# A change to a kernel

A Trainium2 kernel in raw Bass. Each change is traced through the code before it is run; then its result is given, and at the end why.

## The inputs

From the reference program:

~~~python
kernel_name = 'mk_prb_d1_jaxref_r8_8f3465'
~~~

The reference program's inputs, by name, type and shape:

~~~text
L0_attn_x: float32 [4, 512, 128]
L0_attn_g1: float32 [128]
L0_attn_b1: float32 [128]
L0_attn_Wqkv_a: float32 [128, 384]
L0_attn_bqkv_a: float32 [384]
L0_attn_Wp_a: float32 [128, 128]
L0_attn_bp_a: float32 [128]
L0_attn_Wqkv_s: float32 [128, 384]
L0_attn_bqkv_s: float32 [384]
L0_attn_Wo_s: float32 [128, 128]
L0_attn_bo_s: float32 [128]
L0_attn_Wo: float32 [128, 128]
L0_attn_bo: float32 [128]
L0_attn_gm: float32 [128]
L0_attn_bm: float32 [128]
L0_attn_W1: float32 [128, 512]
L0_attn_b1m: float32 [512]
L0_attn_W2: float32 [512, 128]
L0_attn_b2m: float32 [128]
L0_ffn_weight: float32 [128, 128]
L0_ffn_bias: float32 [128]
~~~

## The kernel

This version passes the check below. Parts that the changes do not touch are left out, as marked.

~~~python
from contextlib import ExitStack
import concourse.bass as bass
from concourse import mybir
P = 128
H = 16
E = 8
C = 128
VW = 32
NPROD = 6
KROWS = NPROD * E
CROWS = 3
KPAD = 96
NEG = -1e30
LN_EPS = 1e-5
DEN_EPS = 1e-6
ELU_SHIFT = 1e-4
FP8_MAX = 448.0
AMAX_MIN = 1e-12
FP8_MIN_NORMAL = 2.0 ** -6
FP8_ROUND = 1.5 * 2.0 ** 20
EXPONENT_BITS = 0x7F800000
ALU = mybir.AluOpType
ACT = mybir.ActivationFunctionType
# ... lines 24 to 27 left out
AX_X = mybir.AxisListType.X
QA, KA, QS, KS = range(4)
def attention_block_kernel(nc, x, g1, b1, Wqkv_a, bqkv_a, Wp_a, bp_a, Wqkv_s, bqkv_s, Wo_s, bo_s,
                           Wo, bo, gm, bm, W1, b1m, W2, b2m, ffn_w, ffn_b, out):
    B, L, D = x.shape
    N = L // C
    F = W1.shape[1]
    FC = F // P
    SCALE = float(E) ** -0.5
    assert D == P and H * E == D and B % 2 == 0
    RUNS = [(0, 3), (3, 2), (5, 1)]
    QUERIES = (QA, QS)
    SOFT = [(0, 0, 8), (0, 8, 8)] + [(m, 4 * g, 4) for m in range(1, N) for g in range(4)]
    NT = len(SOFT)
    LAST_TILE = {m: max(i for i, t in enumerate(SOFT) if t[0] == m) for m in range(N)}
    PREP_LINEAR = ["xTa", "xTb", f"p{KS}", f"p{QS}"]
    PREP_REST = [f"p{QA}", f"p{KA}", "vs", "kn"]
    LINEAR = ["l1nat", "l0T", "cTa", "l2nat", "l1T", "l3nat", "l2T", "l3T", "cTb"]
    MISC = {
# ... lines 47 to 51 left out
    SLOT = {stage: {name: i for i, name in enumerate(names)} for stage, names in MISC.items()}
    M_START, M_LOOP, M_END = len(MISC["start"]), len(MISC["loop"]), len(MISC["end"])
    M_ALL = M_START + (B - 1) * M_LOOP + M_END
    assert M_START % 2 == M_LOOP % 2 == M_END % 2 == 0
    PA = 4
    N_LIN = 2 * N
    SC_ORDER = [("lin", i) for i in range(PA)]
# ... lines 59 to 61 left out
    SC_SLOT = {use: i for i, use in enumerate(SC_ORDER)}
    NSC = len(SC_ORDER)
    assert NSC % 2 == 0
    N_ACC = 2 * N
    LAG = 3
    DVE_MASKS = (5, 8, 11)
    KEEP = 3e38
    with ExitStack() as ctx:
        def sb(name, shape, dt=F32):
            return ctx.enter_context(nc.sbuf_tensor(name, shape, dt))
        def sem(name):
            return ctx.enter_context(nc.semaphore(name))
# ... lines 74 to 94 left out
        xn_all = sb("xn_all", [P, B, N, P])
        xh_all = sb("xh_all", [P, B, N, P])
# ... lines 97 to 100 left out
        mv = sb("mv", [P, B * N, 2])
        var = sb("var", [P, B * N])
        sd = sb("sd", [P, B * N])
        rs = sb("rs", [P, B * N])
# ... lines 105 to 116 left out
        parts = [sb(f"parts{i}", [P, 3, L], BF16) for i in range(4)]
        rest = sb("rest", [P, 4, L])
# ... lines 119 to 134 left out
        oT = sb("oT", [P, 2, L])
        x1_all = xh_all
        c_rest = rest[0:H, 0, :]
        wp = pa_all[:, 2, 0:2 * P].rearrange("p (a d) -> p a d", a=2)
        wpT = pa_all[:, 2, 2 * P:4 * P].rearrange("p (a d) -> p a d", a=2)
# ... lines 140 to 148 left out
        o_sb = k_lin
        q_e = rest
        sc = [ctx.enter_context(nc.psum_tensor(f"sc{i}", [P, 1024], F32)) for i in range(2)]
        acc = [ctx.enter_context(nc.psum_tensor(f"acc{i}", [P, 512], F32)) for i in range(2)]
        misc = [ctx.enter_context(nc.psum_tensor(f"misc{i}", [P, 512], F32)) for i in range(2)]
# ... lines 154 to 162 left out
        sd_ready = sem("sd_ready")
        shift_ready = sem("shift_ready")
        xh_ready = sem("xh_ready")
        bias_ready = sem("bias_ready")
        pre_ready = sem("pre_ready")
        pre_full = sem("pre_full")
        amax_ready = sem("amax_ready")
        quantised = sem("quantised")
        xh_loaded = sem("xh_loaded")
        misc_full = sem("misc_full")
        sc_full = sem("sc_full")
        acc_full = sem("acc_full")
        c_ready = sem("c_ready")
        c_copied = sem("c_copied")
        xh_rest_ready = sem("xh_rest_ready")
        rs_ready = sem("rs_ready")
        xn_rest_ready = sem("xn_rest_ready")
        min_ready = sem("min_ready")
        exp_ready = sem("exp_ready")
        phi_ready = sem("phi_ready")
        state_ready = sem("state_ready")
        pa_used = sem("pa_used")
        tiles_taken = sem("tiles_taken")
        loads_begun = sem("loads_begun")
        lin_masked = sem("lin_masked")
        masked = sem("masked")
        dve_masked = sem("dve_masked")
# ... lines 190 to 195 left out
        misc_drained = [sem("misc_drained0"), sem("misc_drained1")]
        sc_drained = [sem("sc_drained0"), sem("sc_drained1")]
        acc_drained = [sem("acc_drained0"), sem("acc_drained1")]
        parts_ready = [sem(f"parts_ready{i}") for i in range(4)]
        scratch_written = [sem(f"scratch_written{i}") for i in range(4)]
        stacked = [sem(f"stacked{i}") for i in range(4)]
        scratch = [nc.dram_tensor(f"scratch{i}", (3, E, H, L), BF16, kind="Internal").ap() for i in range(4)]
# ... lines 203 to 207 left out
        early = [
            (w_cols[:, KS, :], Wqkv_s[:, P:2 * P]), (w_cols[:, QS, :], Wqkv_s[:, 0:P]),
            (w_nat[:, P:2 * P], Wqkv_s[:, 2 * P:3 * P]), (w_nat[:, 2 * P:3 * P], Wqkv_s[:, P:2 * P]),
            (w_cols[:, QA, :], Wqkv_a[:, 0:P]), (w_cols[:, KA, :], Wqkv_a[:, P:2 * P]),
            (w_nat[:, 0:P], Wqkv_a[:, 2 * P:3 * P]),
            (b_nat[:, P:2 * P], bqkv_s[2 * P:3 * P].partition_broadcast(P)),
# ... lines 214 to 224 left out
        EARLY_ALL = 16 * (len(early) + len(early_cols))
        LATE_ALL = 16 * (len(late) + len(late_cols))
        PRE_FULL = 4
        SC_MLP = 1 + B * (NSC // 2) + 2
        CONST_EARLY = 5
        CONST_ALL = 11
        class Use:
            def __init__(self, stage, b, name):
# ... lines 233 to 235 left out
                self.bank = misc[slot % 2]
                self.drained = misc_drained[slot % 2]
                if stage == "loop":
                    self.count_full = b * M_LOOP + (before + slot + 1)
                    self.count_open = b * (M_LOOP // 2) + (before // 2 + slot // 2)
                else:
                    self.count_full = before + slot + 1
                    self.count_open = before // 2 + slot // 2
                self.count_drained = self.count_open + 1
        def wait_misc_full(eng, it, name):
            eng.wait_ge(misc_full, Use(*it, name).count_full)
        def wait_misc_drained(eng, it, name):
            use = Use(*it, name)
            eng.wait_ge(use.drained, use.count_drained)
        def sc_of(use):
            return sc[SC_SLOT[use] % 2]
        def wait_sc_full(eng, b, use):
            eng.wait_ge(sc_full, b * NSC + SC_SLOT[use] + 1)
        def wait_sc_drained(eng, b, use):
            u = SC_SLOT[use]
            eng.wait_ge(sc_drained[u % 2], b * (NSC // 2) + u // 2 + 2)
        def unit(u):
            return f"{'ls'[u // N]}{u % N}"
        def apart(eng):
            eng.wait_ge(const_ready, 1)
        block = ctx.enter_context(nc.Block())
        @block.sync
        def _(sp):
            sp.dma_start(xn_all[:, 0, :, :], x_dram[0]).then_inc(x_loaded[0], 16)
            for dst, src in early:
                sp.dma_start(dst, src).then_inc(early_loaded, 16)
            for b in range(1, B):
                sp.dma_start(xn_all[:, b, :, :], x_dram[b]).then_inc(x_loaded[b], 16)
            for dst, src in late:
                sp.dma_start(dst, src).then_inc(late_loaded, 16)
            for dst, src in late_cols:
                sp.dma_start(dst, src.rearrange("(k p) -> p k", p=P), allow_slow_non_contiguous=True)\
                  .then_inc(late_loaded, 16)
            def load_tokens(b):
                sp.wait_ge(xh_rest_ready, 1)
                sp.wait_ge(xh_ready, 2)
                sp.dma_start(xh[:, :, :], xh_all[:, b, :, :]).then_inc(xh_loaded, 16)
            def write_parts(i, b, first=False):
                apart(sp)
                sp.wait_ge(parts_ready[i], b + 1)
                if b is not 0:
                    sp.sem_inc(loads_begun, 1)
                    sp.wait_ge(stacked[i], 16 * len(RUNS) * b)
                for part in range(3):
                    sp.dma_start(scratch[i][part].rearrange("e h t -> h e t"), parts[i][:, part, :])\
                      .then_inc(scratch_written[i], 16)
            def load_stack(i, b):
                apart(sp)
                sp.wait_ge(scratch_written[i], 16 * 3 * (b + 1))
                for run, (g, n) in enumerate(RUNS):
                    if i in QUERIES:
                        src = scratch[i][run:run + 1].rearrange("a e h t -> a e (h t)").to_broadcast([n, E, H * L])
                    else:
                        src = scratch[i][0:n].rearrange("a e h t -> (a e) (h t)")
                    sp.dma_start(stack[i][g * E:(g + n) * E, :, :].rearrange("r h t -> r (h t)"), src)\
                      .then_inc(stacked[i], 16)
            def load_maxima(b, half):
                apart(sp)
                sp.wait_ge(c_ready, 2 * b + half + 1)
                tokens = slice(half * L // 2, (half + 1) * L // 2)
                for r in range(CROWS):
                    sp.dma_start(stack[QA][KPAD + r:KPAD + r + 1, :, tokens], c_parts[:, r, tokens])\
                      .then_inc(c_stacked[half], 16)
            sp.wait_ge(stacks_cleared, 4)
            for pair in ((KS, QS), (QA, KA)):
                for i in pair:
                    write_parts(i, 0, first=True)
# ... lines 308 to 310 left out
            with sp.Fori(0, B - 1) as b:
                load_tokens(b + 1)
                for i in (QA, KA):
                    load_stack(i, b)
                load_maxima(b, 0)
                write_parts(KS, b + 1)
                load_maxima(b, 1)
                write_parts(QS, b + 1)
                apart(sp)
                wait_sc_full(sp, b, ("lin", N_LIN - 1))
                sp.sem_inc(loads_begun, 1)
# ... lines 322 to 346 left out
        def _(pool):
# ... lines 348 to 353 left out
            for tile, value in small:
                pool.memset(tile[tuple(slice(None) for _ in tile.shape)], value).then_inc(const_set, 1)
            for i, word in ((KS, 0), (QS, 0), (QA, 0), (KA, 0x3F803F80)):
                pool.memset(stack[i][:, :, :].rearrange("p h t -> p (h t)").bitcast(U32), word)\
                    .then_inc(stacks_cleared, 1)
# ... lines 359 to 372 left out
                .then_inc(const_ready, 1)
            pool.affine_select(out=mask_win[:, :, 1, :], in_=mask_win[:, :, 1, :], pattern=[[0, 2], [-1, C]],
                               compare_op=ALU.is_ge, fill=NEG, base=0, channel_multiplier=1)\
                .then_inc(const_ready, 1)
            pool.affine_select(out=mask_first[:, :, :], in_=mask_first[:, :, :], pattern=[[0, 4], [-1, C]],
                               compare_op=ALU.is_ge, fill=NEG, base=0, channel_multiplier=1)\
                .then_inc(const_ready, 1)
            pool.affine_select(out=window[:, 0, :], in_=window[:, 0, :], pattern=[[-1, C]],
                               compare_op=ALU.is_gt, fill=0.0, base=0, channel_multiplier=1).then_inc(const_ready, 1)
            pool.affine_select(out=window[:, 1, :], in_=window[:, 1, :], pattern=[[1, C]],
                               compare_op=ALU.is_ge, fill=0.0, base=0, channel_multiplier=-1)\
                .then_inc(const_ready, 1)
            pool.wait_ge(rs_ready, 1)
            for t in range(2 * N, B * N):
                x_t = xn_all[:, t // N, t % N, :]
                ins = pool.tensor_scalar(x_t, x_t, mv[:, t, 0:1], rs[:, t:t + 1], ALU.subtract, ALU.mult)
            ins.then_inc(xn_rest_ready, 1)
            pool.wait_ge(late_loaded, LATE_ALL)
            pool.tensor_tensor(b_out[:, :], b_out2[:, 0, :], b_out2[:, 1, :], ALU.add).then_inc(const_ready, 1)
            def masks(b, by_dve):
                for t in range(N_LIN):
                    wait_sc_drained(pool, b, ("lin", t))
                    pool.sem_inc(tiles_taken, 1)
                    p = pa[t % PA].rearrange("p (h r) -> p h r", r=C)
                    pool.affine_select(out=p, in_=p, pattern=[[0, 8], [1, C]], compare_op=ALU.is_ge,
                                       fill=0.0, base=0, channel_multiplier=-1).then_inc(lin_masked, 1)
                for i, (m, h0, nh) in enumerate(SOFT):
                    if i in by_dve:
                        continue
                    wait_sc_drained(pool, b, ("exp", i))
                    pool.sem_inc(tiles_taken, 1)
                    k = (N_LIN + i) % PA
                    if m == 0:
                        p = pa[k].rearrange("p (h r) -> p h r", r=C)
                        pool.affine_select(out=p, in_=p, pattern=[[0, nh], [1, C]], compare_op=ALU.is_ge,
                                           fill=0.0, base=0, channel_multiplier=-1).then_inc(masked, 1)
                    else:
                        p = pa[k].rearrange("p (h w r) -> p h w r", w=2, r=C)
                        pool.affine_select(out=p[:, :, 0, :], in_=p[:, :, 0, :], pattern=[[0, nh], [-1, C]],
                                           compare_op=ALU.is_gt, fill=0.0, base=0, channel_multiplier=1)
                        pool.affine_select(out=p[:, :, 1, :], in_=p[:, :, 1, :], pattern=[[0, nh], [1, C]],
                                           compare_op=ALU.is_ge, fill=0.0, base=0, channel_multiplier=-1)\
                            .then_inc(masked, 1)
            with pool.Fori(0, B - 1) as b:
                masks(b, DVE_MASKS)
            masks(B - 1, ())
            with pool.Fori(0, B) as b:
                pool.wait_ge(x_again, 16 * (b + 1))
                pool.tensor_tensor(r3.rearrange("p (n d) -> p n d", d=P), r3.rearrange("p (n d) -> p n d", d=P),
                                   b_out[:, :].rearrange("p (a d) -> p a d", a=1).to_broadcast([P, N, P]),
                                   ALU.add).then_inc(resid_ready, 1)
                pool.wait_ge(resid_ready, b + 1)
                pool.wait_ge(sc_drained[1], SC_MLP + b + 1)
                pool.tensor_tensor(o_sb[:, :], r2, r3, ALU.add).then_inc(out_ready, 1)
        @block.scalar
        def _(act):
            for dst, src in early_cols:
                act.dma_start(dst, src.rearrange("(k p) -> p k", p=P), allow_slow_non_contiguous=True)\
                   .then_inc(early_loaded, 16)
            def root(j, first, last):
                tokens = slice(first * N, last * N)
                act.wait_ge(var_ready, j)
                nc.scalar.activation(sd[:, tokens], var[:, tokens], ACT.Sqrt).then_inc(sd_ready, 1)
            def second_norm(j, first, last):
                act.wait_ge(shift_ready, j)
                for b in range(first, last):
                    for n in range(N):
                        t = b * N + n
                        dst = xh_all[:, b, n, :] if b else xh[:, n, :]
                        ins = nc.scalar.activation(dst, xn_all[:, b, n, :], ACT.Identity,
                                                   scale=rs[:, t:t + 1], bias=shift[:, t:t + 1])
                    ins.then_inc(xh_ready, 1)
            def drain(it, name, dst, src, func=ACT.Copy, **kw):
                use = Use(*it, name)
                act.wait_ge(misc_full, use.count_full)
                nc.scalar.activation(dst, use.bank[src], func, **kw).then_inc(use.drained, 1)
            def turned(it, k):
                half = L // 2
                drain(it, ("xTa", "xTb")[k], xT[:, k * half:(k + 1) * half], (slice(None), slice(0, half)),
                      ACT.Identity, scale=cols[:, 4:5], bias=cols[:, 5:6])
            def project(it, b, i):
                if it[0] != "start":
                    act.wait_ge(parts_ready[i], b)
                drain(it, f"p{i}", f[:, i, :], (slice(None), slice(None)), ACT.Identity,
                      scale=SCALE if i in (QA, QS) else 1.0, bias=gb[:, i:i + 1])
            def exp_min(b, c):
                j = (1, 0, 2)[c]
                act.wait_ge(min_ready, 3 * b + c + 1)
                nc.scalar.activation(phi[:, j, :], phi[:, j, :], ACT.Exp).then_inc(exp_ready, 1)
            def copy_lin(b, t):
                wait_sc_full(act, b, ("lin", t))
                if t >= PA:
                    act.wait_ge(acc_full, b * N + (t - PA) // 2 + 1)
                nc.scalar.activation(pa[t % PA], sc_of(("lin", t))[:, :], ACT.Copy)\
                    .then_inc(sc_drained[SC_SLOT["lin", t] % 2], 1)
            def save_acc(it, b, u):
                if u < N:
                    act.wait_ge(acc_full, b * N + u + 1)
                else:
                    act.wait_ge(pa_used, b * NT + LAST_TILE[u - N] + 1)
                if u >= 2:
                    wait_misc_full(act, it, unit(u - 2) + "nat")
                nc.scalar.activation(acc_s[u % 2][:, :], acc[u % 2][:, :], ACT.Copy)\
                    .then_inc(acc_drained[u % 2], 1)
            def save_T(it, u):
                kind, n = u // N, u % N
                drain(it, unit(u) + "T", oT[:, kind, n * C:(n + 1) * C], (slice(None), slice(0, C)))
            def copy_maxima(it, half):
                use = Use(*it, ("cTa", "cTb")[half])
                act.wait_ge(misc_full, use.count_full)
                sem_done = c_copied if it[0] == "end" and half else use.drained
                nc.scalar.activation(c_f[:, half * L // 2:(half + 1) * L // 2], use.bank[0:H, 0:L // 2], ACT.Copy)\
                    .then_inc(sem_done, 1)
            def attend(it, b):
                more = it[0] == "loop"
                for t in range(PA):
                    copy_lin(b, t)
                    if more and t in (1, 3):
                        turned(it, t // 2)
                copy_lin(b, 4)
                if more:
                    project(it, b + 1, KS)
                copy_lin(b, 5)
                save_acc(it, b, 0)
                if more:
                    exp_min(b + 1, 0)
                copy_lin(b, 6)
                save_acc(it, b, 1)
                copy_lin(b, 7)
                save_acc(it, b, 2)
                if more:
                    project(it, b + 1, QS)
                save_acc(it, b, 3)
                save_T(it, 0)
                copy_maxima(it, 0)
                for n in range(1, N):
                    save_T(it, n)
                copy_maxima(it, 1)
                for i in range(NT + 8):
                    if more and i in (1, 5):
                        exp_min(b + 1, 1 + i // 5)
                    if i < NT:
                        wait_sc_full(act, b, ("exp", i))
                        if i < PA:
                            act.wait_ge(acc_full, b * N + (N_LIN - PA + i) // 2 + 1)
                        else:
                            act.wait_ge(pa_used, b * NT + i - PA + 1)
                        nc.scalar.activation(pa[(N_LIN + i) % PA], sc_of(("exp", i))[:, :], ACT.Exp)\
                            .then_inc(sc_drained[SC_SLOT["exp", i] % 2], 1)
                    if more and i in (0, 1):
                        project(it, b + 1, (QA, KA)[i])
                    for m in range(N):
                        if i == LAST_TILE[m] + LAG + 1:
                            save_acc(it, b, N + m)
                        if i == LAST_TILE[m] + LAG + 5:
                            save_T(it, N + m)
                    if not more and i == LAST_TILE[N - 1] + LAG + 2:
                        root(5, 0, B - 1)
            root(1, 0, 1)
            root(2, 0, 1)
            second_norm(1, 0, 1)
            act.wait_ge(early_loaded, EARLY_ALL)
            act.wait_ge(bias_ready, 2)
            start = ("start", 0)
            turned(start, 0)
            turned(start, 1)
            project(start, 0, KS)
            project(start, 0, QS)
            root(3, 1, B)
            project(start, 0, QA)
            project(start, 0, KA)
            for c in range(2):
                exp_min(0, c)
            act.wait_ge(pre_full, 2)
            for k in range(2):
                nc.scalar.activation(wpT[:, k, :], sc[k][:, 0:P], ACT.Copy).then_inc(sc_drained[k], 1)
            exp_min(0, 2)
            act.wait_ge(pre_full, 4)
            for k in range(2):
                nc.scalar.activation(w_mix[:, k, :], acc[k][:, 0:P], ACT.Copy).then_inc(acc_drained[k], 1)
            root(4, 1, B)
            second_norm(2, 1, 2)
            with act.Fori(0, B - 1) as b:
                attend(("loop", b), b)
            attend(("end", B - 1), B - 1)
            root(6, B - 1, B)
            def turned_quantised(t):
                act.wait_ge(pre_full, PRE_FULL + t + 1)
                width = P if t == 1 else L
                first = max(t - 1, 0) * L
                dst = wqT[:, :] if t == 1 else xqT_all[:, first:first + L]
                nc.scalar.activation(dst, sc[t % 2][:, 0:width // 2].bitcast(BF16), ACT.Copy)\
                    .then_inc(sc_drained[t % 2], 1)
            def gelus(b):
                act.wait_ge(sc_full, NSC * B + b)
                for k in range(FC):
                    act.wait_ge(misc_full, M_ALL + 6 * b + 2 + k)
                    nc.scalar.activation(hid[:, k, :], misc[(1 + k) % 2][:, :], ACT.Gelu, bias=b1c[:, k:k + 1])\
                        .then_inc(misc_drained[(1 + k) % 2], 1)
            for t in range(B):
                turned_quantised(t)
            with act.Fori(0, B - 1) as b:
                gelus(b)
            turned_quantised(B)
            gelus(B - 1)
        @block.vector
        def _(dve):
            done = [0]
            base = [0]
            def step(ins):
                done[0] += 1
                ins.then_inc(dve_step, 1)
                dve.wait_ge(dve_step, base[0] + done[0])
            def rsqrt(tokens, j):
                nc.vector.tensor_scalar(var[:, tokens], mv[:, tokens, 1], LN_EPS, None, ALU.add).then_inc(var_ready, 1)
                rsqrt_end(tokens, j)
            def rsqrt_end(tokens, j):
                ve, root, r, t = var[:, tokens], sd[:, tokens], rs[:, tokens], rt[:, tokens]
                dve.wait_ge(sd_ready, j)
                step(nc.vector.reciprocal(r, root))
                step(nc.vector.tensor_tensor(t, r, r, ALU.mult))
                step(nc.vector.tensor_tensor(t, t, ve, ALU.mult))
                step(nc.vector.tensor_scalar(t, t, -0.5, 1.5, ALU.mult, ALU.add))
                step(nc.vector.tensor_tensor(r, r, t, ALU.mult))
            def norm(j, k, first, last):
                tokens = slice(first * N, last * N)
                for t in range(first * N, last * N):
                    if k == 0 and t % N == 0:
                        dve.wait_ge(x_loaded[t // N], 16)
                    if k == 1 and t == 2 * N:
                        dve.wait_ge(xn_rest_ready, 1)
                    ins = nc.vector.bn_stats(st_all[:, t // N, t % N, :], xn_all[:, t // N, t % N, :])
                step(ins)
                for t in range(first * N, last * N):
                    ins = nc.vector.bn_aggr(mv[:, t, :], st_all[:, t // N, t % N, :])
                step(ins)
                rsqrt(tokens, j)
                if k == 0:
                    if last == B:
                        dve.sem_inc(rs_ready, 1)
                    for t in range(first * N, min(last, 2) * N):
                        x_t = xn_all[:, t // N, t % N, :]
                        ins = nc.vector.tensor_scalar(x_t, x_t, mv[:, t, 0:1], rs[:, t:t + 1],
                                                      ALU.subtract, ALU.mult)
                    step(ins)
                else:
                    nc.vector.scalar_tensor_tensor(out=shift[:, tokens], in0=mv[:, tokens, 0], scalar=-1.0,
                                                   in1=rs[:, tokens], op0=ALU.mult, op1=ALU.mult)\
                        .then_inc(shift_ready, 1)
            def add_rows(it, name, v, o):
                use = Use(*it, name)
                dve.wait_ge(misc_full, use.count_full)
                row = b_nat[:, o:o + P].rearrange("p (h e) -> p h e", e=E)
                for n in range(N):
                    ins = nc.vector.tensor_tensor(v[:, n, :, 0:E],
                                                  use.bank[:, n * C:(n + 1) * C].rearrange("p (h e) -> p h e", e=E),
                                                  row, ALU.add)
                ins.then_inc(use.drained, 1)
            def split(i, src):
                step(nc.vector.tensor_copy(parts[i][:, 0, :], src))
                step(nc.vector.tensor_tensor(rest[:, i, :], src, parts[i][:, 0, :], ALU.subtract))
                step(nc.vector.tensor_copy(parts[i][:, 1, :], rest[:, i, :]))
                nc.vector.tensor_tensor(parts[i][:, 2, :], rest[:, i, :], parts[i][:, 1, :], ALU.subtract)\
                    .then_inc(parts_ready[i], 1)
            def elu_begin(it, c):
                if c < 2:
                    wait_misc_drained(dve, it, f"p{(KS, QS)[c]}")
                src = (f[:, KS, :], f[:, QS, :], k_lin[:, :])[c]
                nc.vector.tensor_scalar(phi[:, (1, 0, 2)[c], :], src, 0.0, None, ALU.min).then_inc(min_ready, 1)
                step(nc.vector.tensor_scalar(src, src, 0.0, ELU_SHIFT, ALU.max, ALU.add))
            def elu_end(b, c):
                src, dst = (f[:, KS, :], f[:, QS, :], k_lin[:, :])[c], phi[:, (1, 0, 2)[c], :]
                dve.wait_ge(exp_ready, 3 * b + c + 1)
                nc.vector.tensor_tensor(dst, dst, src, ALU.add).then_inc(phi_ready, 1)
            def split_linear(b, c):
                dve.wait_ge(phi_ready, 3 * b + c + 1)
                split((KS, QS)[c], phi[:, (1, 0)[c], :])
            def prepare_values(it):
                add_rows(it, "vs", v_s, P)
                use = Use(*it, "kn")
                dve.wait_ge(misc_full, use.count_full)
                nc.vector.tensor_tensor(k_lin[:, :].rearrange("p (n d) -> p n d", d=P),
                                        use.bank[:, :].rearrange("p (n d) -> p n d", d=P),
                                        b_nat[:, 2 * P:3 * P].rearrange("p (a d) -> p a d", a=1)
                                        .to_broadcast([P, N, P]), ALU.add).then_inc(use.drained, 1)
                dve.wait_ge(use.drained, use.count_drained)
                elu_begin(it, 2)
            def mask_window(b, i):
                wait_sc_drained(dve, b, ("exp", i))
                p = pa[(N_LIN + i) % PA].rearrange("p (h k) -> p h k", k=2 * C)
                nc.vector.tensor_tensor(p, p, window[:, :, :].rearrange("p (a w) r -> p a (w r)", a=1)
                                        .to_broadcast([P, 4, 2 * C]), ALU.min).then_inc(dve_masked, 1)
            def prepare_window(it, i):
                wait_misc_drained(dve, it, f"p{i}")
                split(i, f[:, i, :])
            def add_state(it, b, n):
                use = Use(*it, "kv12" if n else "kv0")
                dve.wait_ge(misc_full, use.count_full)
                o = 2 * P * (n // 2)
                m = use.bank[:, o:o + H * (E + 1)].rearrange("p (h f) -> p h f", h=H)
                if n == 0:
                    nc.vector.tensor_tensor(state[0][:, :, 0:E + 1], m, own_head[:, :, :], ALU.mult)\
                        .then_inc(use.drained, 1)
                else:
                    if n > 1:
                        dve.wait_ge(state_ready, 2 * b + n - 1)
                        nc.vector.tensor_tensor(kv_new[:, :, :], m, own_head[:, :, :], ALU.mult)\
                            .then_inc(use.drained, 1)
                        dve.wait_ge(use.drained, use.count_drained)
                    else:
                        step(nc.vector.tensor_tensor(kv_new[:, :, :], m, own_head[:, :, :], ALU.mult))
                        wait_misc_drained(dve, it, "kv0")
                    nc.vector.tensor_tensor(state[n][:, :, 0:E + 1], state[n - 1][:, :, 0:E + 1],
                                            kv_new[:, :, :], ALU.add).then_inc(state_ready, 1)
            def split_maxima(it, half):
                tokens = slice(half * L // 2, (half + 1) * L // 2)
                if it[0] == "end" and half:
                    dve.wait_ge(c_copied, 1)
                else:
                    wait_misc_drained(dve, it, ("cTa", "cTb")[half])
                step(nc.vector.tensor_copy(c_parts[:, 0, tokens], c_f[:, tokens]))
                step(nc.vector.tensor_tensor(c_rest[:, tokens], c_f[:, tokens], c_parts[:, 0, tokens], ALU.subtract))
                step(nc.vector.tensor_copy(c_parts[:, 1, tokens], c_rest[:, tokens]))
                nc.vector.tensor_tensor(c_parts[:, 2, tokens], c_rest[:, tokens], c_parts[:, 1, tokens],
                                        ALU.subtract).then_inc(c_ready, 1)
            def top(b, i):
                m, h0, nh = SOFT[i]
                wait_sc_full(dve, b, ("max", i))
                nc.vector.tensor_reduce(negc[:, m, h0:h0 + nh],
                                        sc_of(("max", i))[:, :].rearrange("p (h s) -> p h s", h=nh),
                                        AX_X, ALU.max, negate=True).then_inc(sc_drained[SC_SLOT["max", i] % 2], 1)
            def normalise(it, u):
                kind = u // N
                use = Use(*it, unit(u) + "nat")
                dve.wait_ge(misc_full, use.count_full)
                m = use.bank[:, :].rearrange("p (h f) -> p h f", f=VW)
                if kind == 0:
                    step(nc.vector.tensor_scalar(den[:, :], m[:, :, E], DEN_EPS, None, ALU.add))
                step(nc.vector.reciprocal(rden[:, :], m[:, :, E] if kind else den[:, :]))
                if u >= 2:
                    wait_misc_full(dve, it, unit(u - 2) + "T")
                nc.vector.tensor_tensor(nat[u % 2][:, :].rearrange("p (h e) -> p h e", e=E), m[:, :, 0:E],
                                        rden[:, :].rearrange("p (h a) -> p h a", a=1).to_broadcast([P, H, E]),
                                        ALU.mult).then_inc(use.drained, 1)
            rows = []
            def token_stats(first, last):
                for t in range(first, last):
                    ins = nc.vector.bn_stats(st_all[:, t // N, t % N, :], x1_all[:, t // N, t % N, :])
                step(ins)
                for t in range(first, last):
                    ins = nc.vector.bn_aggr(mv[:, t, :], st_all[:, t // N, t % N, :])
                step(ins)
            def norm_tokens(b):
                for n in range(N):
                    ins = nc.vector.tensor_scalar(hn[:, n, :], x1_all[:, b, n, :], mv[:, b * N + n, 0:1],
                                                  rs[:, bass.ds(b * N + n, 1)], ALU.subtract, ALU.mult)
                ins.then_inc(h_ready, 1)
            y, big = q_e[:, QS, :], q_e[:, KS, :]
            def quantise(k, dst, src, scale, w):
                if k:
                    dve.wait_ge(quantised, k)
                step(nc.vector.tensor_scalar(y[:, 0:w], src, scale, None, ALU.mult))
                step(nc.vector.tensor_scalar(big[:, 0:w].bitcast(I32), y[:, 0:w].bitcast(I32),
                                             EXPONENT_BITS, None, ALU.bitwise_and))
                step(nc.vector.tensor_scalar(big[:, 0:w], big[:, 0:w], FP8_MIN_NORMAL, FP8_ROUND,
                                             ALU.max, ALU.mult))
                step(nc.vector.tensor_tensor(y[:, 0:w], y[:, 0:w], big[:, 0:w], ALU.add))
                nc.vector.tensor_tensor(dst, y[:, 0:w], big[:, 0:w], ALU.subtract).then_inc(quantised, 1)
            def attend(it, b):
                more = it[0] == "loop"
                after = {4: 0, 6: 1, 9: 2, 12: 3}
                for i in range(NT):
                    top(b, i)
                    if i == 9:
                        split_maxima(it, 0)
                    if i in after:
                        normalise(it, after[i])
                    if not more and i == 3:
                        nc.vector.tensor_reduce(am[:, 0:1], xn_all[:, :, :, :].rearrange("p b n d -> p (b n d)"),
                                                AX_X, ALU.max, apply_absolute_value=True)
                        nc.vector.tensor_reduce(am[:, 1:2], wf[:, :], AX_X, ALU.max, apply_absolute_value=True)\
                            .then_inc(amax_ready, 1)
                    if more:
                        if i == 0:
                            elu_begin(it, 0)
                        if i == 2:
                            elu_end(b + 1, 0)
                            split_linear(b + 1, 0)
                split_maxima(it, 1)
                if more:
# ... lines 763 to 767 left out
                    mask_window(b, 5)
                    normalise(it, N)
                    prepare_window(it, QA)
                    mask_window(b, 8)
                    normalise(it, N + 1)
                    mask_window(b, 11)
                    prepare_window(it, KA)
                    normalise(it, N + 2)
                    add_rows(it, "va", v_a, 0)
                    normalise(it, N + 3)
                    for n in range(N - 1):
                        add_state(it, b + 1, n)
                else:
                    use = Use(*it, "cTb")
                    dve.wait_ge(misc_full, use.count_full)
                    nc.vector.tensor_reduce(am1[:, :], use.bank[0:1, 2 * P:4 * P].rearrange("p (a d) -> p a d", a=2),
                                            AX_X, ALU.max).then_inc(use.drained, 1)
                    dve.wait_ge(use.drained, use.count_drained)
                    nc.vector.tensor_scalar(am1[:, :], am1[:, :], AMAX_MIN, None, ALU.max).then_inc(amax_ready, 1)
                    normalise(it, N)
                    use = Use(*it, "amb")
                    dve.wait_ge(misc_full, use.count_full)
                    nc.vector.tensor_copy(amb[:, :], use.bank[:, 0:2]).then_inc(use.drained, 1)
                    dve.wait_ge(use.drained, use.count_drained)
                    step(nc.vector.reciprocal(amb[:, :], amb[:, :]))
                    step(nc.vector.tensor_scalar(fscale[:, :], amb[:, :], FP8_MAX, None, ALU.mult))
                    step(nc.vector.reciprocal(finv[:, :], fscale[:, :]))
                    step(nc.vector.tensor_tensor(dequant[:, :], finv[:, 0:1], finv[:, 1:2], ALU.mult))
                    rows[:] = [xn_all[:, t, :, :].rearrange("p n d -> p (n d)") for t in range(B)]
                    quantise(0, xq[:, 0, :], rows[0], fscale[:, 0:1], L)
                    normalise(it, N + 1)
                    quantise(1, wq[:, :], wf[:, :], fscale[:, 1:2], P)
                    quantise(2, xq[:, 1, :], rows[1], fscale[:, 0:1], L)
                    normalise(it, N + 2)
                    quantise(3, xq[:, 2, :], rows[2], fscale[:, 0:1], L)
                    token_stats(0, (B - 1) * N)
                    normalise(it, N + 3)
                    rsqrt(slice(0, (B - 1) * N), 5)
                    norm_tokens(0)
                use = Use(*it, "mix")
                dve.wait_ge(misc_full, use.count_full)
                step(nc.vector.tensor_tensor(x1_all[:, b, :, :], use.bank[:, :].rearrange("p (n d) -> p n d", d=P),
                                             xn_all[:, b, :, :], ALU.add))
                nc.vector.tensor_tensor(x1_all[:, b, :, :], x1_all[:, b, :, :],
                                        b_mix[:, :].rearrange("p (a d) -> p a d", a=1).to_broadcast([P, N, P]),
                                        ALU.add).then_inc(use.drained, 1)
            norm(1, 0, 0, 1)
            norm(2, 1, 0, 1)
            dve.wait_ge(early_loaded, EARLY_ALL)
            nc.vector.tensor_scalar(gb[:, :], cols[:, 0:4], 1.0, None, ALU.mult).then_inc(bias_ready, 1)
            dve.wait_ge(bias_ready, 1)
            nc.vector.tensor_scalar(gb[:, 0:4:2], cols[:, 0:4:2], SCALE, None, ALU.mult).then_inc(bias_ready, 1)
            norm(3, 0, 1, B)
            start = ("start", 0)
            elu_begin(start, 0)
            elu_begin(start, 1)
            dve.wait_ge(const_ready, CONST_EARLY)
            for c in range(2):
                elu_end(0, c)
                split_linear(0, c)
            prepare_values(start)
            elu_end(0, 2)
            dve.wait_ge(late_loaded, LATE_ALL)
            step(nc.vector.tensor_scalar(pre_col[:, :], cols[:, 8:9], cols[:, 9:10], None, ALU.add))
            nc.vector.tensor_scalar(pre, ones[:, :], pre_col[:, :], None, ALU.mult).then_inc(pre_ready, 1)
            prepare_window(start, QA)
            prepare_window(start, KA)
            add_rows(start, "va", v_a, 0)
            for n in range(N - 1):
                add_state(start, 0, n)
            use = Use(*start, "pre")
            dve.wait_ge(misc_full, use.count_full)
            nc.vector.tensor_tensor(b_mix[:, :], use.bank[:, 0:P], bo_rows, ALU.add).then_inc(use.drained, 1)
            norm(4, 1, 1, B)
            dve.wait_ge(shift_ready, 2)
            for t in range(2 * N, B * N):
                ins = nc.vector.tensor_scalar(xh_all[:, t // N, t % N, :], xn_all[:, t // N, t % N, :],
                                              mv[:, t, 0:1], rs[:, t:t + 1], ALU.subtract, ALU.mult)
            ins.then_inc(xh_rest_ready, 1)
            before = done[0]
            LOOP_STEPS = 6 + 3 + 12 + 1 + 3 * N + 1
            done[0] = 0
            with dve.Fori(0, B - 1) as b:
                base[0] = b * LOOP_STEPS + before
                attend(("loop", b), b)
            assert done[0] == LOOP_STEPS
            base[0] = 0
            done[0] = before + (B - 1) * LOOP_STEPS
            attend(("end", B - 1), B - 1)
            def norm_columns(bank, count):
                dve.wait_ge(misc_full, count)
                nc.vector.tensor_scalar(hT[:, :], misc[bank][:, :], cols[:, 6:7], cols[:, 7:8], ALU.mult, ALU.add)\
                    .then_inc(misc_drained[bank], 1)
            def sums(b, bank, full, drained):
                dve.wait_ge(sc_drained[1], SC_MLP + b)
                dve.wait_ge(misc_full, full)
                nc.vector.scalar_tensor_tensor(out=r1, in0=misc[bank][:, :], scalar=dequant[:, 0:1],
                                               in1=x1_all[:, b, :, :].rearrange("p n d -> p (n d)"),
                                               op0=ALU.mult, op1=ALU.add).then_inc(misc_drained[bank], 1)
                dve.wait_ge(misc_drained[bank], drained)
                dve.wait_ge(resid_ready, b + 1)
                dve.wait_ge(sc_full, NSC * B + b + 1)
                nc.vector.tensor_tensor(r2, sc[1][:, 0:512], r1, ALU.add).then_inc(sc_drained[1], 1)
            wait_misc_drained(dve, ("end", B - 1), "mix")
            token_stats((B - 1) * N, B * N)
            last_tokens = slice((B - 1) * N, B * N)
            nc.vector.tensor_scalar(var[:, last_tokens], mv[:, last_tokens, 1], LN_EPS, None, ALU.add)\
                .then_inc(var_ready, 1)
            norm_columns(0, M_ALL + 1)
            rsqrt_end(last_tokens, 6)
            quantise(4, xq[:, 3, :], rows[3], fscale[:, 0:1], L)
            with dve.Fori(0, B - 1) as b:
                norm_tokens(b + 1)
                norm_columns(1, M_ALL + 6 * b + 6)
                sums(b, 0, M_ALL + 6 * b + 7, b * 3 + M_ALL // 2 + 4)
            sums(B - 1, 1, M_ALL + 6 * B, 3 * B + M_ALL // 2)
        @block.tensor
        def _(pe):
            def open_misc(it, name):
                use = Use(*it, name)
                if it[0] != "start" or use.count_open > 0:
                    pe.wait_ge(use.drained, use.count_open)
                return use.bank
            def open_sc(b, use):
                u = SC_SLOT[use]
                pe.wait_ge(sc_drained[u % 2], b * (NSC // 2) + u // 2 + 1)
                return sc[u % 2]
            def open_acc(b, u):
                pe.wait_ge(acc_drained[u % 2], b * (N_ACC // 2) + u // 2 + 1)
                return acc[u % 2]
            def turn(it, b, k):
                if k == 0:
                    if it[0] == "start":
                        pe.wait_ge(xh_ready, 1)
                    else:
                        pe.wait_ge(xh_loaded, 16 * b)
                m = open_misc(it, ("xTa", "xTb")[k])
                for n in range(N // 2):
                    ins = nc.tensor.transpose(m[:, n * C:(n + 1) * C], xh[:, k * N // 2 + n, :], ident[:, :])
                ins.then_inc(misc_full, 1)
            def project(it, i):
                m = open_misc(it, f"p{i}")
                nc.tensor.matmul(m[:, :], w_cols[:, i, :], xT[:, :], start=True, stop=True).then_inc(misc_full, 1)
            def natural(it, name, o):
                m = open_misc(it, name)
                for n in range(N):
                    ins = nc.tensor.matmul(m[:, n * C:(n + 1) * C], xT[:, n * C:(n + 1) * C], w_nat[:, o:o + P],
                                           start=True, stop=True)
                ins.then_inc(misc_full, 1)
            def key_values(it, b, n):
                if n == 0:
                    pe.wait_ge(phi_ready, 3 * (b + 1))
                m = open_misc(it, "kv12" if n else "kv0")
                for c in range(n, 2 * n + 1):
                    o = 2 * P * (c // 2)
                    ins = nc.tensor.matmul(m[:, o:o + H * (E + 1)], phi[:, 2, c * C:(c + 1) * C],
                                           v_s[:, c, :, 0:E + 1], start=True, stop=True)
                ins.then_inc(misc_full, 1)
            def lin_scores(b, t):
                dst = open_sc(b, ("lin", t))
                n, h0 = t // 2, 8 * (t % 2)
                for hh in range(8):
                    ins = nc.tensor.matmul(dst[:, hh * C:(hh + 1) * C],
                                           stack[KS][0:KPAD, h0 + hh, n * C:(n + 1) * C],
                                           stack[QS][0:KPAD, h0 + hh, n * C:(n + 1) * C], start=True, stop=True)
                ins.then_inc(sc_full, 1)
# ... lines 934 to 948 left out
            def exp_scores(b, i):
                mc, h0, nh = SOFT[i]
                t = open_sc(b, ("exp", i))
                half = 8 // nh
                for hh in range(nh):
                    for w in range(half):
                        key = (mc - half + 1 + w) * C
                        o = (hh * half + w) * C
                        ins = nc.tensor.matmul(t[:, o:o + C], stack[KA][0:KPAD + CROWS, h0 + hh, key:key + C],
                                               stack[QA][0:KPAD + CROWS, h0 + hh, mc * C:(mc + 1) * C],
                                               start=True, stop=True)
                ins.then_inc(sc_full, 1)
# ... lines 961 to 998 left out
            def to_tokens(it, b, u):
                m = open_misc(it, unit(u) + "nat")
                pe.wait_ge(acc_drained[u % 2], b * (N_ACC // 2) + u // 2 + 2)
                for g in range(4):
                    ins = nc.tensor.transpose(m[:, g * C:(g + 1) * C], acc_s[u % 2][:, g * C:(g + 1) * C],
                                              ident[:, :])
                ins.then_inc(misc_full, 1)
            def to_columns(it, u):
                m = open_misc(it, unit(u) + "T")
                wait_misc_drained(pe, it, unit(u) + "nat")
                nc.tensor.transpose(m[:, 0:C], nat[u % 2][:, :], ident[:, :]).then_inc(misc_full, 1)
# ... lines 1010 to 1117 left out
            def turn_tokens(b, bank, opened):
                pe.wait_ge(h_ready, b + 1)
                pe.wait_ge(misc_drained[bank], opened)
                for n in range(N):
                    ins = nc.tensor.transpose(misc[bank][:, n * C:(n + 1) * C], hn[:, n, :], ident[:, :])
                ins.then_inc(misc_full, 1)
            def turn_quantised(t):
                pe.wait_ge(quantised, t + 1)
                pe.wait_ge(sc_drained[t % 2], 1 + B * (NSC // 2) + t // 2)
                turned = sc[t % 2][:, 0:256].bitcast(BF16)
                if t == 1:
                    ins = nc.tensor.transpose(turned[:, 0:P], wq[:, :], ident16[:, :])
                else:
                    for n in range(N):
                        ins = nc.tensor.transpose(turned[:, n * C:(n + 1) * C],
                                                  xq[:, max(t - 1, 0), n * C:(n + 1) * C], ident16[:, :])
                ins.then_inc(pre_full, 1)
# ... lines 1135 to 1167 left out
_INS = ["x", "g1", "b1", "Wqkv_a", "bqkv_a", "Wp_a", "bp_a", "Wqkv_s", "bqkv_s", "Wo_s", "bo_s", "Wo", "bo",
        "gm", "bm", "W1", "b1m", "W2", "b2m"]
_INS = ["L0_attn_" + n for n in _INS] + ["L0_ffn_weight", "L0_ffn_bias"]
def kernel(**inputs):
# ... lines 1172 to 1176 left out
    for name in _INS:
        a = _np.ascontiguousarray(inputs[name])
        arrays[name] = a
        args.append(nc.dram_tensor(name, a.shape, F32, kind="ExternalInput").ap())
    shape = arrays["L0_attn_x"].shape
    args.append(nc.dram_tensor("out", shape, F32, kind="ExternalOutput").ap())
# ... lines 1183 to 1186 left out
~~~

## The check

Each version is built for the chip and then run in the instruction-level simulator with its race detector on. The run must end, and the outputs must be finite and agree with the reference within bounds. A version can fail by a data race, a semaphore race, a deadlock, NaN or inf, wrong values, a read of memory that it has not written, or a refusal by the build. The simulator fills memory that was never written with NaN and refuses most reads of bytes that still belong to an earlier tile.

## Change 1, to the kernel above

~~~diff
--- before.py
+++ after.py
@@ -174,7 +174,8 @@
         acc_full = sem("acc_full")
         c_ready = sem("c_ready")
         c_copied = sem("c_copied")
-        xh_rest_ready = sem("xh_rest_ready")
+        part_copied = sem("part_copied")
+        rest_ready = sem("rest_ready")
         rs_ready = sem("rs_ready")
         xn_rest_ready = sem("xn_rest_ready")
         min_ready = sem("min_ready")
@@ -272,8 +273,8 @@
                 sp.dma_start(dst, src.rearrange("(k p) -> p k", p=P), allow_slow_non_contiguous=True)\
                   .then_inc(late_loaded, 16)
             def load_tokens(b):
-                sp.wait_ge(xh_rest_ready, 1)
-                sp.wait_ge(xh_ready, 2)
+                apart(sp)
+                sp.wait_ge(xh_ready, b + 1)
                 sp.dma_start(xh[:, :, :], xh_all[:, b, :, :]).then_inc(xh_loaded, 16)
             def write_parts(i, b, first=False):
                 apart(sp)
@@ -382,6 +383,13 @@
             pool.affine_select(out=window[:, 1, :], in_=window[:, 1, :], pattern=[[1, C]],
                                compare_op=ALU.is_ge, fill=0.0, base=0, channel_multiplier=-1)\
                 .then_inc(const_ready, 1)
+            for k, i in enumerate((QA, KA)):
+                pool.wait_ge(part_copied, k + 1)
+                pool.tensor_tensor(rest[:, i, :], f[:, i, :], parts[i][:, 0, :], ALU.subtract).then_inc(rest_ready, 1)
+            for k, i in enumerate((QA, KA)):
+                pool.wait_ge(part_copied, k + 3)
+                pool.tensor_tensor(parts[i][:, 2, :], rest[:, i, :], parts[i][:, 1, :], ALU.subtract)\
+                    .then_inc(parts_ready[i], 1)
             pool.wait_ge(rs_ready, 1)
             for t in range(2 * N, B * N):
                 x_t = xn_all[:, t // N, t % N, :]
@@ -527,7 +535,7 @@
                         if i == LAST_TILE[m] + LAG + 5:
                             save_T(it, N + m)
                     if not more and i == LAST_TILE[N - 1] + LAG + 2:
-                        root(5, 0, B - 1)
+                        root(6, 0, B - 1)
             root(1, 0, 1)
             root(2, 0, 1)
             second_norm(1, 0, 1)
@@ -536,13 +544,20 @@
             start = ("start", 0)
             turned(start, 0)
             turned(start, 1)
+            root(3, 1, B)
             project(start, 0, KS)
             project(start, 0, QS)
-            root(3, 1, B)
             project(start, 0, QA)
             project(start, 0, KA)
+            for i in (QA, KA):
+                use = Use(*start, f"p{i}")
+                act.wait_ge(use.drained, use.count_drained)
+                nc.scalar.activation(parts[i][:, 0, :], f[:, i, :], ACT.Copy).then_inc(part_copied, 1)
             for c in range(2):
                 exp_min(0, c)
+            for k, i in enumerate((QA, KA)):
+                act.wait_ge(rest_ready, k + 1)
+                nc.scalar.activation(parts[i][:, 1, :], rest[:, i, :], ACT.Copy).then_inc(part_copied, 1)
             act.wait_ge(pre_full, 2)
             for k in range(2):
                 nc.scalar.activation(wpT[:, k, :], sc[k][:, 0:P], ACT.Copy).then_inc(sc_drained[k], 1)
@@ -550,12 +565,13 @@
             act.wait_ge(pre_full, 4)
             for k in range(2):
                 nc.scalar.activation(w_mix[:, k, :], acc[k][:, 0:P], ACT.Copy).then_inc(acc_drained[k], 1)
-            root(4, 1, B)
+            root(4, 1, 2)
             second_norm(2, 1, 2)
+            root(5, 2, B)
             with act.Fori(0, B - 1) as b:
                 attend(("loop", b), b)
             attend(("end", B - 1), B - 1)
-            root(6, B - 1, B)
+            root(7, B - 1, B)
             def turned_quantised(t):
                 act.wait_ge(pre_full, PRE_FULL + t + 1)
                 width = P if t == 1 else L
@@ -802,7 +818,7 @@
                     quantise(3, xq[:, 2, :], rows[2], fscale[:, 0:1], L)
                     token_stats(0, (B - 1) * N)
                     normalise(it, N + 3)
-                    rsqrt(slice(0, (B - 1) * N), 5)
+                    rsqrt(slice(0, (B - 1) * N), 6)
                     norm_tokens(0)
                 use = Use(*it, "mix")
                 dve.wait_ge(misc_full, use.count_full)
@@ -830,20 +846,21 @@
             dve.wait_ge(late_loaded, LATE_ALL)
             step(nc.vector.tensor_scalar(pre_col[:, :], cols[:, 8:9], cols[:, 9:10], None, ALU.add))
             nc.vector.tensor_scalar(pre, ones[:, :], pre_col[:, :], None, ALU.mult).then_inc(pre_ready, 1)
-            prepare_window(start, QA)
-            prepare_window(start, KA)
             add_rows(start, "va", v_a, 0)
             for n in range(N - 1):
                 add_state(start, 0, n)
             use = Use(*start, "pre")
             dve.wait_ge(misc_full, use.count_full)
             nc.vector.tensor_tensor(b_mix[:, :], use.bank[:, 0:P], bo_rows, ALU.add).then_inc(use.drained, 1)
-            norm(4, 1, 1, B)
-            dve.wait_ge(shift_ready, 2)
-            for t in range(2 * N, B * N):
-                ins = nc.vector.tensor_scalar(xh_all[:, t // N, t % N, :], xn_all[:, t // N, t % N, :],
-                                              mv[:, t, 0:1], rs[:, t:t + 1], ALU.subtract, ALU.mult)
-            ins.then_inc(xh_rest_ready, 1)
+            norm(4, 1, 1, 2)
+            norm(5, 1, 2, B)
+            dve.wait_ge(shift_ready, 3)
+            dve.wait_ge(xh_ready, 2)
+            for b in range(2, B):
+                for t in range(b * N, (b + 1) * N):
+                    ins = nc.vector.tensor_scalar(xh_all[:, b, t % N, :], xn_all[:, b, t % N, :],
+                                                  mv[:, t, 0:1], rs[:, t:t + 1], ALU.subtract, ALU.mult)
+                ins.then_inc(xh_ready, 1)
             before = done[0]
             LOOP_STEPS = 6 + 3 + 12 + 1 + 3 * N + 1
             done[0] = 0
@@ -874,7 +891,7 @@
             nc.vector.tensor_scalar(var[:, last_tokens], mv[:, last_tokens, 1], LN_EPS, None, ALU.add)\
                 .then_inc(var_ready, 1)
             norm_columns(0, M_ALL + 1)
-            rsqrt_end(last_tokens, 6)
+            rsqrt_end(last_tokens, 7)
             quantise(4, xq[:, 3, :], rows[3], fscale[:, 0:1], L)
             with dve.Fori(0, B - 1) as b:
                 norm_tokens(b + 1)
~~~

### Trace

1. Hunks in order.
 - Semaphores: `xh_rest_ready` goes; `part_copied` and `rest_ready` come.
 - `load_tokens`: `apart(sp)`, then one wait `xh_ready >= b + 1`.
 - Pool: four `tensor_tensor` on `f`, `rest`, `parts` for QA and KA, incrementing `rest_ready` and `parts_ready`.
 - Scalar `attend`: `root(5…)` becomes `root(6…)`.
 - Scalar start: `root(3)` moves before the projections; four bf16 copies into `parts` are added.
 - Scalar: `root(4,1,2)`, `second_norm`, `root(5,2,B)`, and a last `root(7)`.
 - Vector: `rsqrt` index 6; start `prepare_window` calls removed; `norm(4,1,1,2)` and `norm(5,1,2,B)`; `xh_all` written per batch with `xh_ready`; `rsqrt_end` index 7.

2. Is the new split of QA and KA ordered on every buffer? Scalar drains `p0` into `f[:, 0, :]`, then waits `use.drained >= use.count_drained` before copying `f` to `parts[0][:, 0, :]`. Another increment cannot stand in for that drain: the next user of the bank is opened by TensorE only after `pe.wait_ge(use.drained, use.count_open)`, which includes it. `part_copied` then reads 1 for QA part 0, 2 for KA part 0, 3 for QA part 1, 4 for KA part 1; Scalar alone increments it, and the Trainium skill gives its queue as strict FIFO.

3. Pool trip k=0 waits 1, reads `f[:,0]` and `parts[0][:,0]`, writes `rest[:,0]`, and sets `rest_ready` to 1. Trip k=1 waits 2 and sets 2. Scalar waits 1 and 2 before reading those rows and writing part 1. Pool's second loop waits 3 and 4. Its own write of `rest` is therefore ordered before its second read through Scalar's wait on `rest_ready`. Each added instruction has a producer wait.

4. Could the Pool increment of `parts_ready[i]` mix with the loop's Vector increment? Pool brings it from 0 to 1. In trip b=0, Scalar's `project(it, 1, i)` waits `parts_ready[i] >= 1`, then overwrites `f[:, i]` and increments the misc drain. Vector's `prepare_window` waits that drain before its split brings the count to 2. Thus 2 always follows 1, and Pool has finished reading `f` before it is rewritten. `write_parts(i, 0)` on the sync queue needs 1, which Pool's final write alone gives.

5. Could `c_rest = rest[0:H, 0, :]`, or the loop's split, overwrite bytes still used by Pool, Scalar or the DMA? Pool's last read precedes `parts_ready`. The sync queue writes scratch after it, waits `scratch_written >= 48`, and then loads the stacks. `exp_scores` uses `stack[QA]` and `stack[KA]`; the TensorE waits on `stacked` and `max_scores` are left out. Vector's first `split_maxima` waits the drained `cTa`, after `top` 0 to 9 whose scores come from TensorE. Vector made these same writes to the same rows behind this chain before the change, and the new earlier writers all precede its head, `parts_ready`. Rows KS and QS of `rest` are disjoint from 0 and 1.

6. Are the operands legal? Every Pool operand added is an SBUF tensor: `f`, `rest`, `parts`. None lies in PSUM, which the Trainium skill forbids to GpSimd. Scalar writes bf16 to SBUF, so the PSUM narrow-write rule does not arise. Part 0, rest, part 1 and part 2 carry the same arithmetic as `split`: rounded copy, fp32 difference, rounded copy, difference to bf16.

7. Does the start deadlock? `root(3)` needs `var_ready` 3. Vector reaches it after `norm(1)`, `norm(2)`, the early loads and `bias_ready`, then the `x_loaded` waits; Scalar has already served roots 1 and 2, and no projection is needed. Moving it earlier closes no cycle. Scalar's first copies need only its own drains.
 `exp_min(0,0)` and `(0,1)` need `min_ready` 1 and 2 from `elu_begin`, which need only the KS and QS drains. `rest_ready` needs Pool, which is past its constant instructions and waits only for `part_copied`. Vector's `CONST_EARLY` could be a concern if the fifth increment came after the new Pool block. Of the 11 increments in `CONST_ALL`, only `b_out` is printed after the block and the rest stand before it, so 5 is met.

8. Continue: after `part_copied` 4, Scalar waits `pre_full` 2, whose TensorE lines are left out and unaltered. `exp_min(0,2)` follows and lets Vector's `elu_end(0,2)` proceed. Pool then waits `rs_ready`, incremented in `norm(3)`, long before. It normalises batches 2 and 3 (the calls with `xq[:,3]` and `rows[3]` indicate B = 4) and sets `xn_rest_ready`. No link of this runs back to Pool's later work.

9. Count the norms. `var_ready`: norms 1 to 5 give 1..5, the end `rsqrt` gives 6, the last tokens 7. `root` calls in order wait 1, 2, 3, 4, 5, 6, 7 and set `sd_ready` to the same numbers; Vector waits 1 to 5, then 6, then 7. `shift_ready`: `norm(2)` 1, `norm(4)` 2, `norm(5)` 3; Scalar's `second_norm(2,1,2)` waits 2 and Vector waits 3. Scalar's order root 4, second_norm 2, root 5 matches Vector's order norm 4, norm 5. No cycle.

10. Does `norm(4)` skip a needed wait? It covers tokens N to 2N-1, batch 1, which Vector itself normalised in `norm(3)` with `step(ins)`. Pool may be reading `mv` and `rs` at tokens 2N and above meanwhile; `norm(4)` writes `mv`, `var`, `rs`, `rt` and `shift` only below 2N. `norm(5)` starts at t=2N, where `dve.wait_ge(xn_rest_ready, 1)` holds before anything of Pool's is overwritten.

11. Can different increments meet an `xh_ready` wait? Scalar gives 1 for batch 0 and 2 for batch 1. Vector waits `xh_ready >= 2` before its writes, so batch 2 gives 3 and batch 3 gives 4. Sync trips b=0,1,2 call `load_tokens(1,2,3)` and wait 2, 3, 4: exactly the batch loaded. TensorE's start wait is 1, Scalar's alone. The added Vector wait closes the suspicion.

12. With `xh_rest_ready` gone, may the first load overwrite `xh` while TensorE reads it? The count 2 comes after Scalar's `turned(start, 1)`, which waited for `misc_full` of `xTb`, after both transposes of `xh`. Later loads keep the sync queue's unaltered end-of-trip waits. `x1_all` aliases `xh_all`, yet the write of row b follows the load of that row a trip earlier and the scores derived from it.

13. Vector bookkeeping: six steps of the two removed `prepare_window` calls vanish and `norm(5)` adds its own, but `before = done[0]` is computed afterwards, and `LOOP_STEPS` counts only the loop. The removed waits on `p0` and `p1` drains guarded only `f`, now read by Scalar and Pool with their own waits. Nothing in the remaining start code reads `f[:, QA]` or `f[:, KA]` on Vector.

14. No printed fault remains. The riskiest new access is Pool's and Scalar's shared handling of `rest` and `parts`, closed by `pool.wait_ge(part_copied, k + 3)` and `act.wait_ge(rest_ready, k + 1)`; the two-engine `xh_ready` is closed by `dve.wait_ge(xh_ready, 2)`. The left-out TensorE and sync lines are the residual doubt. The forecast is a pass.

Verdict before the run: it passes the check (chance of passing: 86 in 100).

### Result

The version passed the check.

## Why change 1 passed

A near version failed with a data race:

~~~text
RaceCondition: Single-core race (core 0)
READ(f) without proper synchronization with prior op WRITE(f) which is Activation instruction #16, but this READ is only synchronized with Activation instructions through #15.
Prior Instruction I-559 : ACT Activation wait:S[misc_full]>=5 out=[dt.float32@f_set:[[2048, 128], [1, 512]]] in=[dt.float32@misc0_set:[[512, 128], [1, 512]], dt.float32@gb_set:[[4, 128], [1, 1]], 0.3535533905932738, 0] func=ActivationFunctionType.Identity  update:S[misc_drained0]++1
[cut]
~~~

From that version to this one:

~~~diff
--- before.py
+++ after.py
@@ -422,11 +422,4 @@
                                            compare_op=ALU.is_ge, fill=0.0, base=0, channel_multiplier=-1)\
                             .then_inc(masked, 1)
-            pool.wait_ge(shift_ready, 3)
-            pool.wait_ge(xh_ready, 2)
-            for b in range(2, B):
-                for t in range(b * N, (b + 1) * N):
-                    ins = pool.tensor_scalar(xh_all[:, b, t % N, :], xn_all[:, b, t % N, :],
-                                             mv[:, t, 0:1], rs[:, t:t + 1], ALU.subtract, ALU.mult)
-                ins.then_inc(xh_ready, 1)
             with pool.Fori(0, B - 1) as b:
                 masks(b, DVE_MASKS)
@@ -558,4 +551,6 @@
             project(start, 0, KA)
             for i in (QA, KA):
+                use = Use(*start, f"p{i}")
+                act.wait_ge(use.drained, use.count_drained)
                 nc.scalar.activation(parts[i][:, 0, :], f[:, i, :], ACT.Copy).then_inc(part_copied, 1)
             for c in range(2):
@@ -765,8 +760,8 @@
                 for i in range(NT):
                     top(b, i)
+                    if i == 9:
+                        split_maxima(it, 0)
                     if i in after:
                         normalise(it, after[i])
-                    if i == 9:
-                        split_maxima(it, 0)
                     if not more and i == 3:
                         nc.vector.tensor_reduce(am[:, 0:1], xn_all[:, :, :, :].rearrange("p b n d -> p (b n d)"),
@@ -860,4 +855,11 @@
             norm(4, 1, 1, 2)
             norm(5, 1, 2, B)
+            dve.wait_ge(shift_ready, 3)
+            dve.wait_ge(xh_ready, 2)
+            for b in range(2, B):
+                for t in range(b * N, (b + 1) * N):
+                    ins = nc.vector.tensor_scalar(xh_all[:, b, t % N, :], xn_all[:, b, t % N, :],
+                                                  mv[:, t, 0:1], rs[:, t:t + 1], ALU.subtract, ALU.mult)
+                ins.then_inc(xh_ready, 1)
             before = done[0]
             LOOP_STEPS = 6 + 3 + 12 + 1 + 3 * N + 1
~~~

The rule comes from the message: a read of `f` must be synchronised with the Activation instruction that wrote it. The Trainium skill calls ScalarE's queue strict FIFO. For VectorE it says the pipeline flush does not make a same-engine read after a write safe.

The fragile place is the new Scalar copy of `f[:, i, :]` into `parts[i][:, 0, :]`. Scalar itself wrote `f` in `project`. In the kernel before the change, Vector did this split after `wait_misc_drained(dve, it, f"p{i}")`. The change removes those start calls and replaces that wait with `act.wait_ge(use.drained, use.count_drained)` before each copy.

The near version lacks this wait. Its message names Activation #16 as the write: scale 0.3535533905932738 is `SCALE`, `misc_full` >= 5 fits the start's QA projection, and the update is `misc_drained0`. The reader is not printed. It is likely the QA copy, the first printed later read of that row.

The message says the read is synchronised only through #15. The added wait covers #16, and its second trip covers the KA drain. Pool reads `f` after `part_copied`, so it inherits the order. What the race would do on a chip was not run: the KA projection stands between the QA write and copy, and the skill measures no such ScalarE pair.

The trace in hindsight. The forecast was right. Step 2 decided it: it quotes "`use.drained >= use.count_drained`" before the copy of `f` and shows that TensorE's `pe.wait_ge(use.drained, use.count_open)` keeps another increment from standing in for that drain. Step 14 ranks other accesses as riskiest, but step 2 had already closed the one the near version broke.

Recounted: `part_copied` runs 1 to 4, `var_ready` and `sd_ready` reach 7, `shift_ready` 3, and `xh_ready` 4 with B = 4. Six `step` calls left the start with the two `prepare_window` calls.

Steps 5, 7, 8 and 12 lean partly on left-out lines; the pass settles those doubts in the simulator only.

To carry over. When a split moves to the engine that also wrote its source, check that the wait on that write's completion semaphore moves with it, even though both instructions now share one queue.
